# A change to a kernel

A Trainium2 kernel in raw Bass for eight cores. Each change is traced through the code before it is run; then its result is given, and at the end why.

## The inputs

The reference program's inputs, by name, type and shape, before any split over the cores:

~~~text
x: float32 [16, 512, 256]
adj: float32 [16, 512, 512]
nodemask: float32 [16, 512]
L0_gnn_Wq_w: float32 [256, 256]
L0_gnn_Wq_b: float32 [256]
L0_gnn_Wk_w: float32 [256, 256]
L0_gnn_Wk_b: float32 [256]
L0_gnn_Wv_w: float32 [256, 256]
L0_gnn_Wv_b: float32 [256]
L1_gnn_Wqk: float32 [256, 512]
L1_gnn_Wv: float32 [256, 256]
~~~

## The kernel

This version passes the check below. Parts that the changes do not touch are left out, as marked.

~~~python
from contextlib import ExitStack
import numpy as np
import concourse.bass as bass
from concourse import mybir
F32 = mybir.dt.float32
F32R = mybir.dt.float32r
ALU = mybir.AluOpType
ACT = mybir.ActivationFunctionType
AX_X = mybir.AxisListType.X
CORES = 8
P = 128
LN_EPS = 1e-5
DMA = 16
class Graph:
    def __init__(self, number):
        self.number = number
    def count(self, per, k):
        return self.number * per + k
def graph_layers_kernel(nc, x, adj, adjT, nodemask, wq_cols, wk, wvT, bv, wqkT, wv1, out):
    B, N, D = x.shape
    T = N // P
    KD = D // P
    VC = D + 2
    C_BK = KD * (D + 1)
    C_MASK = C_BK + KD
    INV_SCALE = 1.0 / float(D) ** 0.5
    WARM_UPS = 19
# ... lines 28 to 32 left out
    first, second = Graph(0), Graph(1)
    with ExitStack() as ctx:
        def sb(name, shape, dt=F32):
            return ctx.enter_context(nc.sbuf_tensor(name, shape, dt))
        def sem(name):
            return ctx.enter_context(nc.semaphore(name))
        def f32(t):
            return t.bitcast(F32)
        ps = ctx.enter_context(nc.psum_tensor("ps", [P, 8, 512], F32))
        BANK_WARM, BANK_BIAS, BANK_BQBK, BANK_M0, BANK_M1 = 5, 4, 0, 6, 1
        BANK_TR = 0
        BANK_SPROJ = (2, 6)
        BANK_S2PROJ = (6, 2)
        BANK_V = (4, 5, 6, 7)
        BANK_S = (2, 3, 4, 5)
        BANK_PV = (0, 2, 3, 1)
        BANK_S2 = ((4, 5, 6, 7), (5, 6, 0, 2))
        BANK_V2 = ((4, 1, 3, 2), (5, 6, 4, 0))
        BANK_SMALL = 7
        m1_psum_rows = ps[:, BANK_M1, :].rearrange("p (k d) -> p k d", k=KD)
        def small(n, col, width):
            at = n.number * 256 + col
            return ps[:, BANK_SMALL, at:at + width]
        MAX_COL, SUM_COL = P, P + 8
        def score_bank(t):
            return ps[:, BANK_S[t]]
        def v2_tile(n, t):
            return ps[:, BANK_V2[n.number][t], 0:D]
        ident, ones, neg_half = sb("ident", [P, P]), sb("ones", [P, P]), sb("neg_half", [P, T])
        wk_sb, wq_sb = sb("wk_sb", [P, KD * D]), sb("wq_sb", [P, C_MASK + B * T])
        wk_rows = wk_sb[:].rearrange("p (k d) -> p k d", k=KD)
        wq_bq = wq_sb[:, 0:C_BK].rearrange("p (k d) -> p k d", k=KD)
        bk_col, mask_col = wq_sb[:, C_BK:C_MASK], wq_sb[:, C_MASK:C_MASK + B * T]
        mask_scaled = sb("mask_scaled", [P, B, T])
        bqbk_1, bqbk_col = sb("bqbk_1", [P, 1]), sb("bqbk_col", [P, 1])
        wvT_sb, wqkT_sb, wv1_sb = sb("wvT_sb", [P, KD, D]), sb("wqkT_sb", [P, 2 * KD, D]), sb("wv1_sb", [P, KD, D])
        bv_all = sb("bv_all", [P, D])
        M0h, M0l = sb("M0h", [P, KD, D], F32R), sb("M0l", [P, KD, D], F32R)
        wqkh, wqkl = sb("wqkh", [P, 2 * KD, D], F32R), sb("wqkl", [P, 2 * KD, D], F32R)
        M1h, M1l = sb("M1h", [P, KD, D], F32R), sb("M1l", [P, KD, D], F32R)
        Wvh, Wvl = sb("Wvh", [P, KD, VC], F32R), sb("Wvl", [P, KD, VC], F32R)
        W1h, W1l = sb("W1h", [P, KD, D], F32R), sb("W1l", [P, KD, D], F32R)
        sbias, bqbk = sb("sbias", [P, KD]), sb("bqbk", [P, 1])
        x_in = [sb(f"x_in{i}", [P, T, D]) for i in range(B)]
        adjT_in = [sb(f"adjT_in{i}", [P, T, N]) for i in range(B)]
        adj_in = [sb(f"adj_in{i}", [P, T, N]) for i in range(B)]
        mask_all = [sb(f"mask_all{i}", [P, N]) for i in range(B)]
        x1 = [sb(f"x1_{i}", [P, T, D]) for i in range(B)]
        hT = [(sb(f"hTh{i}", [P, KD, N], F32R), sb(f"hTl{i}", [P, KD, N], F32R)) for i in range(B)]
        h2T = [(sb("h2Th0", [P, KD, N], F32R), sb("h2Tl0", [P, KD, N], F32R)), hT[0]]
        soft = [sb(f"soft{i}", [P, T]) for i in range(B)]
        xn, xn2 = sb("xn", [P, T, D]), sb("xn2", [P, T, D])
# ... lines 85 to 87 left out
        e_row = sb("e_row", [P, T])
# ... lines 89 to 96 left out
        w_products = sb("w_products", [P, T, N])
        w_log = [sb(f"w_log{i}", [P, T]) for i in range(B)]
        max4, neg_max4, neg_max = sb("max4", [T, 1]), sb("neg_max4", [T, P]), sb("neg_max", [P, 1])
        w_exp, w_sum, w_inv = sb("w_exp", [P, T]), sb("w_sum", [P, 1]), sb("w_inv", [P, 1])
        sv = sb("sv", [P, T, D])
        x_landed = [[sem(f"x_landed0{part}") for part in "ab"], [sem("x_landed1")]]
        adjT_landed = [sem(f"adjT_landed{i}") for i in range(B)]
        adj_landed = [sem(f"adj_landed{i}") for i in range(B)]
        mask_landed = [sem(f"mask_landed{i}") for i in range(B)]
        w0_landed, wqk_landed = sem("w0_landed"), sem("wqk_landed")
        wv_landed, wv1_landed, bv_landed = sem("wv_landed"), sem("wv1_landed"), sem("bv_landed")
        ones_ready, const_ready, v_ones = sem("ones_ready"), sem("const_ready"), sem("v_ones")
        mask_ready, bqbk_ready = sem("mask_ready"), sem("bqbk_ready")
        m0_psum, m0h_ready, m0_ready = sem("m0_psum"), sem("m0h_ready"), sem("m0_ready")
        wvh_ready, wvcol_ready, wv_ready = sem("wvh_ready"), sem("wvcol_ready"), sem("wv_ready")
        bias_psum, bias_ready = sem("bias_psum"), sem("bias_ready")
        wqkh_ready, wqkl_ready = sem("wqkh_ready"), sem("wqkl_ready")
        m1_psum, m1h_ready, m1_ready = sem("m1_psum"), sem("m1h_ready"), sem("m1_ready")
        w1h_ready, w1_ready = sem("w1h_ready"), sem("w1_ready")
# ... lines 116 to 121 left out
        v_psum, vh_ready, vl_ready, e_ready = sem("v_psum"), sem("vh_ready"), sem("vl_ready"), sem("e_ready")
# ... lines 123 to 136 left out
        y_by_pool, y_by_dve, stored = sem("y_by_pool"), sem("y_by_dve"), sem("stored")
        X_PARTS, HALVES, TILES1 = (slice(0, 2), slice(2, 4)), (1, 0), (2, 3, 0, 1)
        DVE_XN1 = T - 1
        ACT_XN2 = T // 2
        block = ctx.enter_context(nc.Block())
        @block.sync
        def _(sp):
            sp.dma_start(x_in[0][:, X_PARTS[1]], x_rows[0][:, X_PARTS[1]]).then_inc(x_landed[0][1], DMA)
            sp.wait_ge(const_ready, 3)
            sp.dma_start(wq_sb[:], wq_cols).then_inc(w0_landed, DMA)
            sp.wait_ge(x_landed[0][1], DMA)
            sp.dma_start(wvT_sb[:], wvT.rearrange("(k p) d -> p k d", p=P)).then_inc(wv_landed, DMA)
            sp.dma_start(x_in[1][:], x_rows[1]).then_inc(x_landed[1][0], DMA)
            sp.dma_start(wqkT_sb[:], wqkT.rearrange("(k p) d -> p k d", p=P)).then_inc(wqk_landed, DMA)
            sp.dma_start(bv_all[:], bv.rearrange("(a d) -> a d", a=1).to_broadcast([P, D])).then_inc(bv_landed, DMA)
            sp.dma_start(adjT_in[0][:], adjT_rows[0]).then_inc(adjT_landed[0], DMA)
            for i in range(B):
                if i > 0:
                    sp.dma_start(wv1_sb[:], wv1.rearrange("(k p) d -> p k d", p=P)).then_inc(wv1_landed, DMA)
                    sp.dma_start(adjT_in[i][:], adjT_rows[i]).then_inc(adjT_landed[i], DMA)
                sp.dma_start(mask_all[i][:], nodemask[i:i + 1, :].to_broadcast([P, N])).then_inc(mask_landed[i], DMA)
                sp.dma_start(adj_in[i][:], adj_rows[i]).then_inc(adj_landed[i], DMA)
            stores = 0
            def store(n, tiles):
                sp.dma_start(out_rows[n.number, :, tiles], x1[n.number][:, tiles]).then_inc(stored, DMA)
                return stores + 1
            for tiles in slice(0, 2), slice(2, 3), slice(3, 4):
                sp.wait_ge(y_by_pool, tiles.stop)
                stores = store(first, tiles)
            for tiles in slice(0, 2), slice(2, 3), slice(3, 4):
                sp.wait_ge(y_by_dve, tiles.stop)
                stores = store(second, tiles)
            sp.wait_ge(stored, stores * DMA)
        @block.gpsimd
        def _(pool):
            def power(ve, rstd, var_sem, var_done, rstd_sem):
                pool.wait_ge(var_sem, var_done)
                nc.gpsimd.tensor_tensor(rstd[:], ve[:], neg_half[:], ALU.pow).then_inc(rstd_sem, 1)
            def power_half(half, tiles):
                pool.wait_ge(var1_half, half + 1)
                nc.gpsimd.tensor_tensor(rstd1[:, tiles], ve1[:, tiles], neg_half[:, tiles], ALU.pow).then_inc(rstd1_half, 1)
            def add_value_bias(n):
                nc.gpsimd.tensor_tensor(x_in[n.number][:], x_in[n.number][:],
                                        bv_all[:].rearrange("p (o d) -> p o d", o=1).to_broadcast([P, T, D]),
                                        ALU.add).then_inc(xbv_ready, 1)
            def mask_adjacency(n):
                pool.wait_ge(adj_landed[n.number], DMA)
                pool.wait_ge(mask_landed[n.number], DMA)
                for t in range(T):
                    adj_t = adj_in[n.number][:, t]
                    nc.gpsimd.tensor_tensor(adj_t, adj_t, mask_all[n.number][:], ALU.mult).then_inc(adjm_ready, 1)
            def add_residual(n, t):
                pool.wait_ge(sv_ready, t + 1)
                x1_t = x1[n.number][:, t]
                nc.gpsimd.tensor_tensor(x1_t, sv[:, t], x1_t, ALU.add).then_inc(y_by_pool, 1)
            nc.gpsimd.memset(ones[:], 1.0).then_inc(ones_ready, 1)
            nc.gpsimd.memset(ident[:], 0.0).then_inc(const_ready, 1)
            nc.gpsimd.memset(neg_half[:], -0.5).then_inc(const_ready, 1)
            pool.wait_ge(const_ready, 2)
            nc.gpsimd.affine_select(out=ident[:], in_=ident[:], compare_op=ALU.not_equal, fill=1.0, base=0,
                                    pattern=[[-1, P]], channel_multiplier=1).then_inc(const_ready, 1)
            for half, part in enumerate(HALVES):
                power_half(half, X_PARTS[part])
            power(ve1, rstd1, var1, 1, rstd1_ready)
            pool.wait_ge(bv_landed, DMA)
            pool.wait_ge(xn_by_dve, DVE_XN1)
            pool.wait_ge(xn_by_act, T - DVE_XN1)
            pool.wait_ge(wqkl_ready, 1)
            add_value_bias(first)
            pool.wait_ge(xn_by_act, T - DVE_XN1 + T)
            add_value_bias(second)
            power(ve2, rstd2, var2, 1, rstd2_ready)
            pool.wait_ge(xn2_by_dve, T - ACT_XN2)
            mask_adjacency(first)
            mask_adjacency(second)
            power(ve2, rstd2, var2, 2, rstd2_ready)
            for t in range(T):
                add_residual(first, t)
        @block.scalar
        def _(act):
            def normalise1(n, t):
                act.wait_ge(nmr1_ready, n.count(1, 1))
                nc.scalar.activation(xn[:, t], x_in[n.number][:, t], ACT.Identity, bias=nmr1[:, t:t + 1],
                                     scale=rstd1[:, t:t + 1]).then_inc(xn_by_act, 1)
            def normalise2(n):
                act.wait_ge(nmr2_ready, n.count(1, 1))
                for t in range(ACT_XN2):
                    nc.scalar.activation(xn2[:, t], x1[n.number][:, t], ACT.Identity, bias=nmr2[:, t:t + 1],
                                         scale=rstd2[:, t:t + 1]).then_inc(xn2_by_act, 1)
            def hT_high(n, k):
                act.wait_ge(hT_psum, n.count(KD, k + 1))
                nc.scalar.activation(hT[n.number][0][:, k], ps[:, BANK_TR + k], ACT.Relu).then_inc(hTh_ready, 1)
            def sT_high(n, k):
                act.wait_ge(sT_psum, n.count(KD, k + 1))
                nc.scalar.activation(sTh[:, k], ps[:, BANK_SPROJ[n.number] + k], ACT.Identity, bias=sbias[:, k:k + 1]
                                     ).then_inc(sTh_ready, 1)
            def v_high(n, pair):
                act.wait_ge(v_psum, n.count(T, 2 * pair + 2))
                tiles, banks = slice(2 * pair, 2 * pair + 2), slice(BANK_V[2 * pair], BANK_V[2 * pair] + 2)
                nc.scalar.activation(vh[:, tiles, 0:D], ps[:, banks, 0:D], ACT.Identity).then_inc(vh_ready, 1)
            def exp_scores(n, t):
                act.wait_ge(s_psum, n.count(T, t + 1))
                act.wait_ge(e_ready, n.count(2, t // 2 + 1))
                nc.scalar.activation(score_bank(t), score_bank(t), ACT.Exp, bias=e_row[:, t:t + 1]).then_inc(exp_ready, 1)
            def P_high(n, t):
                act.wait_ge(p_ready, n.count(T, t + 1))
                nc.scalar.activation(Ph[:, t], score_bank(t), ACT.Identity).then_inc(ph_ready, 1)
            def h2T_high(n, k):
                act.wait_ge(h2T_psum, n.count(KD, k + 1))
                nc.scalar.activation(h2T[n.number][0][:, k], ps[:, BANK_TR + k], ACT.Relu).then_inc(h2Th_ready, 1)
            def s2T_high(n, k):
                act.wait_ge(s2T_psum, n.count(KD, k + 1))
                nc.scalar.activation(s2Th[:, k], ps[:, BANK_S2PROJ[n.number] + k], ACT.Identity).then_inc(s2Th_ready, 1)
            def exp_w(n):
                act.wait_ge(negmax_ready, n.count(1, 1))
                nc.scalar.activation(w_exp[:], w_log[n.number][:], ACT.Exp, bias=neg_max[:], accum_out=w_sum[:]
                                     ).then_inc(wexp_ready, 1)
            def softmax(n):
                act.wait_ge(winv_ready, n.count(1, 1))
                nc.scalar.activation(soft[n.number][:], w_exp[:], ACT.Copy, scale=w_inv[:]).then_inc(soft_ready, 1)
            def softmax_v(n, t):
                act.wait_ge(soft_ready, n.count(1, 1))
                act.wait_ge(v2_psum[n.number], t + 1)
                nc.scalar.activation(sv[:, t], v2_tile(n, t), ACT.Copy, scale=soft[n.number][:, t:t + 1]
                                     ).then_inc(sv_ready, 1)
            nc.scalar.dma_start(x_in[0][:, X_PARTS[0]], x_rows[0][:, X_PARTS[0]]).then_inc(x_landed[0][0], DMA)
            act.wait_ge(const_ready, 3)
            nc.scalar.dma_start(wk_sb[:], wk).then_inc(w0_landed, DMA)
            normalise1(first, TILES1[3])
            act.wait_ge(m0_psum, 1)
            nc.scalar.activation(M0h[:], ps[:, BANK_M0:BANK_M0 + KD, 0:D], ACT.Identity).then_inc(m0h_ready, 1)
            hT_high(first, 0)
            hT_high(first, 1)
            act.wait_ge(wv_landed, DMA)
            nc.scalar.activation(Wvh[:, :, 0:D], wvT_sb[:], ACT.Identity).then_inc(wvh_ready, 1)
            act.wait_ge(bias_ready, 1)
            sT_high(first, 0)
            sT_high(first, 1)
            act.wait_ge(wqk_landed, DMA)
            nc.scalar.activation(wqkh[:], wqkT_sb[:], ACT.Identity).then_inc(wqkh_ready, 1)
            normalise1(second, 0)
            v_high(first, 0)
            normalise1(second, 1)
# ... lines 280 to 291 left out
            P_high(first, 3)
            act.wait_ge(m1_psum, 1)
            nc.scalar.activation(M1h[:], m1_psum_rows, ACT.Identity).then_inc(m1h_ready, 1)
            sT_high(second, 0)
            sT_high(second, 1)
# ... lines 297 to 326 left out
        def _(dve):
            def stats(n, t):
                nc.vector.bn_stats(st1[:, t], x_in[n.number][:, t]).then_inc(stats1, 1)
            def variance(st, mom, ve, stats_sem, stats_done, mom_sem, mom_done, var_sem):
                dve.wait_ge(stats_sem, stats_done)
                nc.vector.tensor_tensor(mom[:, 0], st[:, :, 1], st[:, :, 4], ALU.add).then_inc(mom_sem, 1)
                nc.vector.tensor_tensor(mom[:, 1], st[:, :, 1], st[:, :, 4], ALU.subtract).then_inc(mom_sem, 1)
                nc.vector.scalar_tensor_tensor(out=mom[:, 2], in0=st[:, :, 2], scalar=D * LN_EPS, in1=st[:, :, 5],
                                               op0=ALU.add, op1=ALU.add).then_inc(mom_sem, 1)
                dve.wait_ge(mom_sem, mom_done + 2)
                nc.vector.scalar_tensor_tensor(out=mom[:, 3], in0=mom[:, 1], scalar=0.25, in1=mom[:, 1],
                                               op0=ALU.mult, op1=ALU.mult).then_inc(mom_sem, 1)
                dve.wait_ge(mom_sem, mom_done + 4)
                nc.vector.scalar_tensor_tensor(out=ve, in0=mom[:, 2], scalar=1.0 / D, in1=mom[:, 3],
                                               op0=ALU.mult, op1=ALU.add).then_inc(var_sem, 1)
            def variance1_half(half, tiles):
                variance(st1[:, tiles], mom1[:, :, tiles], ve1[:, tiles], stats1, 2 * half + 2, moments1, 4 * half, var1_half)
            def variance1_second():
                variance(st1[:], mom1[:], ve1[:], stats1, 2 * T, moments1, 8, var1)
            def variance2(n):
                variance(st2[:], mom2[:], ve2[:], stats2, n.count(T, T), moments2, 4 * n.number, var2)
            def neg_mean_rstd(mom, rstd, nmr, rstd_sem, rstd_done, nmr_sem):
                dve.wait_ge(rstd_sem, rstd_done)
                nc.vector.scalar_tensor_tensor(out=nmr[:], in0=mom[:, 0], scalar=-0.5, in1=rstd[:],
                                               op0=ALU.mult, op1=ALU.mult).then_inc(nmr_sem, 1)
            def normalise2(n):
                dve.wait_ge(nmr2_ready, n.count(1, 1))
                for t in range(ACT_XN2, T):
                    nc.vector.tensor_scalar(xn2[:, t], x1[n.number][:, t], rstd2[:, t:t + 1], nmr2[:, t:t + 1],
                                            ALU.mult, ALU.add).then_inc(xn2_by_dve, 1)
            def relu_low(high, low, k, high_sem, low_sem, n):
                dve.wait_ge(high_sem, n.count(KD, k + 1))
                nc.vector.scalar_tensor_tensor(out=low[:, k], in0=ps[:, BANK_TR + k], scalar=0.0, in1=f32(high[:, k]),
                                               op0=ALU.max, op1=ALU.subtract).then_inc(low_sem, 1)
            def hT_low(n, k):
                relu_low(*hT[n.number], k, hTh_ready, hTl_ready, n)
            def h2T_low(n, k):
                relu_low(*h2T[n.number], k, h2Th_ready, h2Tl_ready, n)
            def sT_low(n, k):
                dve.wait_ge(sTh_ready, n.count(KD, k + 1))
                nc.vector.scalar_tensor_tensor(out=sTl[:, k], in0=ps[:, BANK_SPROJ[n.number] + k], scalar=sbias[:, k:k + 1],
                                               in1=f32(sTh[:, k]), op0=ALU.add, op1=ALU.subtract
                                               ).then_inc(sTl_ready, 1)
            def s2T_low(n, k):
                dve.wait_ge(s2Th_ready, n.count(KD, k + 1))
                nc.vector.tensor_tensor(s2Tl[:, k], ps[:, BANK_S2PROJ[n.number] + k], f32(s2Th[:, k]), ALU.subtract
                                        ).then_inc(s2Tl_ready, 1)
            def v_low(n, pair):
                tiles, banks = slice(2 * pair, 2 * pair + 2), slice(BANK_V[2 * pair], BANK_V[2 * pair] + 2)
                dve.wait_ge(vh_ready, n.count(2, pair + 1))
                nc.vector.tensor_tensor(vl[:, tiles], ps[:, banks, 0:D], f32(vh[:, tiles, 0:D]), ALU.subtract
                                        ).then_inc(vl_ready, 1)
                nc.vector.tensor_scalar(e_row[:, tiles], ps[:, banks, D], bqbk[:], None, ALU.add).then_inc(e_ready, 1)
            def weigh(n, t):
                dve.wait_ge(exp_ready, n.count(T, t + 1))
                if t == 0:
                    dve.wait_ge(adjT_landed[n.number], DMA)
                nc.vector.tensor_tensor(score_bank(t), score_bank(t), adjT_in[n.number][:, t], ALU.mult).then_inc(p_ready, 1)
            def P_low(n, t):
                dve.wait_ge(ph_ready, n.count(T, t + 1))
                nc.vector.tensor_tensor(Pl[:, t], score_bank(t), f32(Ph[:, t]), ALU.subtract).then_inc(pl_ready, 1)
            def residual(n, t):
                bank = BANK_PV[t]
                dve.wait_ge(pv_psum, n.count(T, t + 1))
                nc.vector.reciprocal(row_inv[:, t:t + 1], ps[:, bank, D:D + 1]).then_inc(inv_ready, 1)
                dve.wait_ge(inv_ready, n.count(T, t + 1))
                dve.wait_ge(xbv_ready, n.count(1, 1))
                nc.vector.scalar_tensor_tensor(out=x1[n.number][:, t], in0=ps[:, bank, 0:D],
                                               scalar=row_inv[:, t:t + 1], in1=x_in[n.number][:, t],
                                               op0=ALU.mult, op1=ALU.add).then_inc(x1_ready, 1)
                dve.wait_ge(x1_ready, n.count(T, t + 1))
                nc.vector.bn_stats(st2[:, t], x1[n.number][:, t]).then_inc(stats2, 1)
            def row_score(n, t):
                dve.wait_ge(s2_psum, n.count(T, t + 1))
                dve.wait_ge(adjm_ready, n.count(T, t + 1))
                dve.wait_ge(mask_ready, 1)
                nc.vector.tensor_tensor_reduce(out=w_products[:, t], in0=ps[:, BANK_S2[n.number][t]],
                                               in1=adj_in[n.number][:, t], scale=mask_scaled[:, n.number, t:t + 1], scalar=0.0,
                                               op0=ALU.mult, op1=ALU.add, accum_out=w_log[n.number][:, t:t + 1]
                                               ).then_inc(w_ready, 1)
            def tile_maxima(n):
                dve.wait_ge(wlogT_psum, n.count(1, 1))
                nc.vector.tensor_reduce(max4[:], small(n, 0, P)[0:T], AX_X, ALU.max).then_inc(max4_ready, 1)
                dve.wait_ge(max4_ready, n.count(1, 1))
                nc.vector.tensor_scalar(neg_max4[:], small(n, 0, P)[0:T], max4[:], -1.0, ALU.max, ALU.mult
                                        ).then_inc(negmax4_ready, 1)
            def maximum(n):
                dve.wait_ge(max_psum, n.count(1, 1))
                nc.vector.tensor_reduce(neg_max[:], small(n, MAX_COL, T), AX_X, ALU.min).then_inc(negmax_ready, 1)
            def inverse_sum(n):
                dve.wait_ge(sum_psum, n.count(1, 1))
                nc.vector.reciprocal(w_inv[:], small(n, SUM_COL, 1)).then_inc(winv_ready, 1)
# ... lines 419 to 422 left out
            def normalise_first(t):
                nc.vector.tensor_scalar(xn[:, t], x_in[0][:, t], mean1[:, t:t + 1], rstd1[:, t:t + 1],
                                        ALU.subtract, ALU.mult).then_inc(xn_by_dve, 1)
            for half, part in enumerate(HALVES):
                tiles = X_PARTS[part]
                dve.wait_ge(x_landed[0][part], DMA)
                for t in range(tiles.start, tiles.stop):
                    stats(first, t)
                variance1_half(half, tiles)
                nc.vector.tensor_scalar(mean1[:, tiles], mom1[:, 0, tiles], 0.5, None, ALU.mult).then_inc(mean1_ready, 1)
            dve.wait_ge(rstd1_half, 1)
            dve.wait_ge(mean1_ready, 2)
            normalise_first(TILES1[0])
            normalise_first(TILES1[1])
            dve.wait_ge(rstd1_half, 2)
            nc.vector.scalar_tensor_tensor(out=nmr1[:, TILES1[3]:TILES1[3] + 1], in0=mom1[:, 0, TILES1[3]:TILES1[3] + 1],
                                           scalar=-0.5, in1=rstd1[:, TILES1[3]:TILES1[3] + 1],
                                           op0=ALU.mult, op1=ALU.mult).then_inc(nmr1_ready, 1)
            normalise_first(TILES1[2])
            dve.wait_ge(m0h_ready, 1)
            nc.vector.tensor_tensor(M0l[:], ps[:, BANK_M0:BANK_M0 + KD, 0:D], f32(M0h[:]), ALU.subtract
                                    ).then_inc(m0_ready, 1)
            hT_low(first, 0)
            hT_low(first, 1)
            dve.wait_ge(w0_landed, 2 * DMA)
            nc.vector.tensor_tensor(bqbk_1[:], bk_col[:, 1:2], wq_bq[:, 1, D:D + 1], ALU.mult).then_inc(bqbk_ready, 1)
            dve.wait_ge(m0_psum, 1)
            nc.vector.tensor_copy(Wvh[:, :, D], ps[:, BANK_M0:BANK_M0 + KD, D]).then_inc(wvcol_ready, 1)
            dve.wait_ge(bqbk_ready, 1)
            nc.vector.scalar_tensor_tensor(out=bqbk_col[:], in0=wq_bq[:, 0, D:D + 1], scalar=bk_col[:, 0:1],
                                           in1=bqbk_1[:], op0=ALU.mult, op1=ALU.add).then_inc(bqbk_ready, 1)
            dve.wait_ge(wvcol_ready, 1)
            nc.vector.tensor_tensor(Wvl[:, :, D], ps[:, BANK_M0:BANK_M0 + KD, D], f32(Wvh[:, :, D]), ALU.subtract
                                    ).then_inc(wv_ready, 1)
            dve.wait_ge(bias_psum, 1)
            nc.vector.tensor_copy(sbias[:], ps[:, BANK_BIAS, 0:KD]).then_inc(bias_ready, 1)
            dve.wait_ge(wvh_ready, 1)
            nc.vector.tensor_tensor(Wvl[:, :, 0:D], wvT_sb[:], f32(Wvh[:, :, 0:D]), ALU.subtract).then_inc(wv_ready, 1)
            dve.wait_ge(x_landed[1][0], DMA)
            stats(second, 0)
            stats(second, 1)
            stats(second, 2)
            stats(second, 3)
            dve.wait_ge(bias_psum, 2)
            nc.vector.tensor_copy(bqbk[:], ps[:, BANK_BQBK, 0:1]).then_inc(bias_ready, 1)
            variance1_second()
            sT_low(first, 0)
            neg_mean_rstd(mom1, rstd1, nmr1, rstd1_ready, 1, nmr1_ready)
            sT_low(first, 1)
            dve.wait_ge(wqkh_ready, 1)
            nc.vector.tensor_tensor(wqkl[:], wqkT_sb[:], f32(wqkh[:]), ALU.subtract).then_inc(wqkl_ready, 1)
            v_low(first, 0)
            v_low(first, 1)
            weigh(first, 0)
# ... lines 477 to 485 left out
            dve.wait_ge(m1h_ready, 1)
            nc.vector.tensor_tensor(M1l[:], m1_psum_rows, f32(M1h[:]), ALU.subtract).then_inc(m1_ready, 1)
            sT_low(second, 0)
            sT_low(second, 1)
            for t in range(T):
                residual(first, t)
            variance2(first)
            dve.wait_ge(wv1_landed, DMA)
            nc.vector.tensor_copy(W1h[:], wv1_sb[:]).then_inc(w1h_ready, 1)
            v_low(second, 0)
# ... lines 496 to 513 left out
            dve.wait_ge(w1h_ready, 1)
            nc.vector.tensor_tensor(W1l[:], wv1_sb[:], f32(W1h[:]), ALU.subtract).then_inc(w1_ready, 1)
            row_score(first, 0)
            neg_mean_rstd(mom2, rstd2, nmr2, rstd2_ready, 2, nmr2_ready)
# ... lines 518 to 534 left out
            for t in range(T):
                dve.wait_ge(v2_psum[second.number], t + 1)
                x1_t = x1[second.number][:, t]
                nc.vector.scalar_tensor_tensor(out=x1_t, in0=v2_tile(second, t), scalar=soft[second.number][:, t:t + 1],
                                               in1=x1_t, op0=ALU.mult, op1=ALU.add).then_inc(y_by_dve, 1)
        @block.tensor
        def _(pe):
            HIGH, LOW = 0, 1
            def accumulate(out_ap, pairs, begins=True, ends=True):
                for i, (stationary, moving) in enumerate(pairs):
                    mm = nc.tensor.matmul(out_ap, stationary, moving, start=begins and i == 0,
                                          stop=ends and i == len(pairs) - 1)
                return mm
            def transposed(src, done):
                for k in range(KD):
                    for t in range(T):
                        mm = nc.tensor.transpose(ps[:, BANK_TR + k, t * P:(t + 1) * P], src[:, t, k * P:(k + 1) * P],
                                                 ident[:])
                    mm.then_inc(done, 1)
            def transpose_first_h():
                for i, t in enumerate(TILES1):
                    if i < DVE_XN1:
                        pe.wait_ge(xn_by_dve, i + 1)
                    else:
                        pe.wait_ge(xn_by_act, i + 1 - DVE_XN1)
                    for k in range(KD):
                        mm = nc.tensor.transpose(ps[:, BANK_TR + k, t * P:(t + 1) * P], xn[:, t, k * P:(k + 1) * P],
                                                 ident[:])
                        if i == T - 1:
                            mm.then_inc(hT_psum, 1)
            def transpose_second_h():
                pe.wait_ge(xn_by_act, T - DVE_XN1 + T)
                transposed(xn, hT_psum)
            def transpose_h2(n):
                pe.wait_ge(xn2_by_act, n.count(ACT_XN2, ACT_XN2))
                pe.wait_ge(xn2_by_dve, n.count(T - ACT_XN2, T - ACT_XN2))
                transposed(xn2, h2T_psum)
            def project(n, weight, h, bank, high_sem, low_sem, done, by_block):
                (wh, wl), (hh, hl) = weight, h
                def high(k, q, **ends):
                    cols = slice(k * P, (k + 1) * P)
                    accumulate(ps[:, bank + k], [(wh[:, q, cols], hh[:, q]), (wl[:, q, cols], hh[:, q])],
                               begins=q == 0, ends=False)
                def low(k):
                    cols = slice(k * P, (k + 1) * P)
                    accumulate(ps[:, bank + k], [(wh[:, q, cols], hl[:, q]) for q in range(KD)], begins=False
                               ).then_inc(done, 1)
                if by_block:
                    pe.wait_ge(high_sem, n.count(KD, 2))
                    for k in range(KD):
                        high(k, 0)
                        high(k, 1)
                        if k == 0:
                            pe.wait_ge(low_sem, n.count(KD, 2))
                        low(k)
                    return
                pe.wait_ge(high_sem, n.count(KD, 1))
                for k in range(KD):
                    high(k, 0)
                pe.wait_ge(high_sem, n.count(KD, 2))
                for k in range(KD):
                    high(k, 1)
                pe.wait_ge(low_sem, n.count(KD, 2))
                for k in range(KD):
                    low(k)
            def values(n, t):
                rows_t = slice(t * P, (t + 1) * P)
                hh, hl = hT[n.number]
                accumulate(ps[:, BANK_V[t], 0:VC],
                           [pair for q in range(KD) for pair in ((hh[:, q, rows_t], Wvh[:, q]),
                                                                 (hh[:, q, rows_t], Wvl[:, q]),
                                                                 (hl[:, q, rows_t], Wvh[:, q]))]).then_inc(v_psum, 1)
            def scores(n, t):
                rows_t = slice(t * P, (t + 1) * P)
                hh, hl = hT[n.number]
                if t == 0:
                    pe.wait_ge(sTh_ready, n.count(KD, KD))
                    pe.wait_ge(sTl_ready, n.count(KD, 1))
                    accumulate(ps[:, BANK_S[t]], [(sTh[:, q, rows_t], h[:, q]) for q in range(KD) for h in (hh, hl)],
                               ends=False)
                    pe.wait_ge(sTl_ready, n.count(KD, KD))
                    accumulate(ps[:, BANK_S[t]], [(sTl[:, q, rows_t], hh[:, q]) for q in range(KD)], begins=False
                               ).then_inc(s_psum, 1)
                    return
                if t == 2:
                    pe.wait_ge(e_ready, n.count(2, 1))
                accumulate(ps[:, BANK_S[t]],
                           [pair for q in range(KD) for pair in ((sTh[:, q, rows_t], hh[:, q]),
                                                                 (sTh[:, q, rows_t], hl[:, q]),
                                                                 (sTl[:, q, rows_t], hh[:, q]))]).then_inc(s_psum, 1)
            def high_rows(n, t):
                rows_t = slice(t * P, (t + 1) * P)
                bank = ps[:, BANK_PV[t], 0:VC]
                for j in range(T):
                    if t == 0:
                        pe.wait_ge(ph_ready, n.count(T, j + 1))
                    accumulate(bank, [(Ph[:, j, rows_t], vh[:, j])], begins=j == 0, ends=False)
                    accumulate(bank[:, 0:D], [(Ph[:, j, rows_t], vl[:, j])], begins=False, ends=False)
            def low_rows(n, t):
                rows_t = slice(t * P, (t + 1) * P)
                bank = ps[:, BANK_PV[t], 0:VC]
                for j in range(T):
                    if t == 0:
                        pe.wait_ge(pl_ready, n.count(T, j + 1))
                    mm = accumulate(bank, [(Pl[:, j, rows_t], vh[:, j])], begins=False, ends=j == T - 1)
                mm.then_inc(pv_psum, 1)
            def weighted_values(n, last_bank_sem):
                pe.wait_ge(vl_ready, n.count(2, 2))
                high_rows(n, 0)
                pe.wait_ge(pl_ready, n.count(T, 1))
                high_rows(n, 1)
                low_rows(n, 0)
                low_rows(n, 1)
                high_rows(n, 2)
                low_rows(n, 2)
                pe.wait_ge(last_bank_sem, 1)
                high_rows(n, 3)
                low_rows(n, 3)
            def scores2(n, tiles):
                hh, hl = h2T[n.number]
                waits = tiles[0] == 0
                for q in range(KD):
                    if waits:
# ... lines 658 to 664 left out
                    for t in tiles:
# ... lines 666 to 668 left out
                        if q == KD - 1:
                            mm.then_inc(s2_psum, 1)
            def values2(n, t):
                rows_t = slice(t * P, (t + 1) * P)
                hh, hl = h2T[n.number]
                accumulate(v2_tile(n, t),
                           [pair for q in range(KD) for pair in ((hh[:, q, rows_t], W1h[:, q]),
                                                                 (hh[:, q, rows_t], W1l[:, q]),
                                                                 (hl[:, q, rows_t], W1h[:, q]))]).then_inc(v2_psum[n.number], 1)
            def values2_beside(n, t, between):
                rows_t = slice(t * P, (t + 1) * P)
                hh, hl = h2T[n.number]
                for q in range(KD):
                    mm = accumulate(v2_tile(n, t), [(hh[:, q, rows_t], W1h[:, q]), (hh[:, q, rows_t], W1l[:, q]),
                                                    (hl[:, q, rows_t], W1h[:, q])], begins=q == 0, ends=q == KD - 1)
                    if q == 0:
                        between()
                mm.then_inc(v2_psum[n.number], 1)
            def log_weights_transposed(n):
                pe.wait_ge(w_ready, n.count(T, T))
                nc.tensor.transpose(small(n, 0, P)[0:T], w_log[n.number][:], ident[:]).then_inc(wlogT_psum, 1)
            def maxima_to_all(n):
                pe.wait_ge(negmax4_ready, n.count(1, 1))
                nc.tensor.transpose(small(n, MAX_COL, T), neg_max4[:], ident[0:T, 0:T]).then_inc(max_psum, 1)
            def sum_to_all(n):
                pe.wait_ge(wexp_ready, n.count(1, 1))
                nc.tensor.matmul(small(n, SUM_COL, 1), ones[:], w_sum[:], start=True, stop=True).then_inc(sum_psum, 1)
            def warm_up(times):
                for _ in range(times):
                    nc.tensor.matmul(ps[:, BANK_WARM, 0:P], ones[:], ones[:], start=True, stop=True)
            pe.wait_ge(ones_ready, 1)
            warm_up(WARM_UPS)
            pe.wait_ge(w0_landed, 2 * DMA)
            for k in range(KD):
                mm = accumulate(ps[:, BANK_M0 + k, 0:D + 1],
                                [(wk_rows[:, q, k * P:(k + 1) * P], wq_bq[:, q]) for q in range(KD)])
            mm.then_inc(m0_psum, 1)
            pe.wait_ge(const_ready, 3)
            transpose_first_h()
            def score_bias():
                for k in range(KD):
                    mm = accumulate(ps[:, BANK_BIAS, k:k + 1],
                                    [(wq_bq[:, q, k * P:(k + 1) * P], bk_col[:, q:q + 1]) for q in range(KD)])
                mm.then_inc(bias_psum, 1)
            def project_s(n):
                project(n, (M0h, M0l), hT[n.number], BANK_SPROJ[n.number], hTh_ready, hTl_ready, sT_psum,
                        n is second)
            def project_s2(n):
                project(n, (M1h, M1l), h2T[n.number], BANK_S2PROJ[n.number], h2Th_ready, h2Tl_ready, s2T_psum,
                        True)
            score_bias()
            pe.wait_ge(m0_ready, 1)
            project_s(first)
            pe.wait_ge(bqbk_ready, 2)
            nc.tensor.matmul(ps[:, BANK_BQBK, 0:1], ones[:], bqbk_col[:], start=True, stop=True
                             ).then_inc(bias_psum, 1)
            pe.wait_ge(wv_ready, 2)
            pe.wait_ge(bias_ready, 1)
            values(first, 0)
            values(first, 1)
            values(first, 2)
            values(first, 3)
            scores(first, 0)
            scores(first, 1)
            pe.wait_ge(bias_ready, 2)
            transpose_second_h()
            scores(first, 2)
            scores(first, 3)
            pe.wait_ge(e_ready, 2)
            project_s(second)
            pe.wait_ge(wqkl_ready, 1)
            for k in range(KD):
                cols = slice(k * P, (k + 1) * P)
                mm = accumulate(m1_psum_rows[:, k],
                                [pair for q in range(KD) for pair in ((wqkh[:, KD + q, cols], wqkh[:, q]),
                                                                      (wqkh[:, KD + q, cols], wqkl[:, q]),
                                                                      (wqkl[:, KD + q, cols], wqkh[:, q]))])
            mm.then_inc(m1_psum, 1)
            pe.wait_ge(v_ones, 1)
            weighted_values(first, m1_ready)
# ... lines 749 to 758 left out
            scores(second, 3)
            pe.wait_ge(e_ready, second.count(2, 2))
            project_s2(first)
            weighted_values(second, m1_ready)
# ... lines 763 to 785 left out
def kernel(x, adj, nodemask, L0_gnn_Wq_w, L0_gnn_Wq_b, L0_gnn_Wk_w, L0_gnn_Wk_b, L0_gnn_Wv_w, L0_gnn_Wv_b,
# ... lines 787 to 789 left out
    def by_partition(a):
        return np.swapaxes(np.reshape(a, (-1, P, a.shape[-1])), 0, 1)
    graphs = x.shape[0] // CORES
    wq_bq = np.concatenate([by_partition(L0_gnn_Wq_w), by_partition(L0_gnn_Wq_b[:, None])], axis=2)
# ... lines 794 to 802 left out
        wq_cols = np.concatenate([np.reshape(a, (P, -1)) for a in (wq_bq, bk, mask)], axis=1)
# ... lines 804 to 807 left out
    ins = [nc.dram_tensor(name, a.shape, F32, kind="ExternalInput").ap() for name, a in in_maps[0].items()]
    out = nc.dram_tensor("out", in_maps[0]["x"].shape, F32, kind="ExternalOutput").ap()
# ... lines 810 to 813 left out
~~~

## The check

Each version is built for the chip and then run in the instruction-level simulator with its race detector on. The run must end, and the outputs must be finite and agree with the reference within bounds. A version can fail by a data race, a semaphore race, a deadlock, NaN or inf, wrong values, a read of memory that it has not written, or a refusal by the build. The simulator fills memory that was never written with NaN and refuses most reads of bytes that still belong to an earlier tile.

## Change 1, to the kernel above

~~~diff
--- before.py
+++ after.py
@@ -39,7 +39,7 @@
         def f32(t):
             return t.bitcast(F32)
         ps = ctx.enter_context(nc.psum_tensor("ps", [P, 8, 512], F32))
-        BANK_WARM, BANK_BIAS, BANK_BQBK, BANK_M0, BANK_M1 = 5, 4, 0, 6, 1
+        BANK_WARM, BANK_BIAS, BANK_M0, BANK_M1 = 5, 4, 6, 1
         BANK_TR = 0
         BANK_SPROJ = (2, 6)
         BANK_S2PROJ = (6, 2)
@@ -72,7 +72,8 @@
         M1h, M1l = sb("M1h", [P, KD, D], F32R), sb("M1l", [P, KD, D], F32R)
         Wvh, Wvl = sb("Wvh", [P, KD, VC], F32R), sb("Wvl", [P, KD, VC], F32R)
         W1h, W1l = sb("W1h", [P, KD, D], F32R), sb("W1l", [P, KD, D], F32R)
-        sbias, bqbk = sb("sbias", [P, KD]), sb("bqbk", [P, 1])
+        bias_cols = sb("bias_cols", [P, KD + 1])
+        sbias, bqbk = bias_cols[:, 0:KD], bias_cols[:, KD:KD + 1]
         x_in = [sb(f"x_in{i}", [P, T, D]) for i in range(B)]
         adjT_in = [sb(f"adjT_in{i}", [P, T, N]) for i in range(B)]
         adj_in = [sb(f"adj_in{i}", [P, T, N]) for i in range(B)]
@@ -103,7 +104,7 @@
         adjT_landed = [sem(f"adjT_landed{i}") for i in range(B)]
         adj_landed = [sem(f"adj_landed{i}") for i in range(B)]
         mask_landed = [sem(f"mask_landed{i}") for i in range(B)]
-        w0_landed, wqk_landed = sem("w0_landed"), sem("wqk_landed")
+        wq_landed, wk_landed, wqk_landed = sem("wq_landed"), sem("wk_landed"), sem("wqk_landed")
         wv_landed, wv1_landed, bv_landed = sem("wv_landed"), sem("wv1_landed"), sem("bv_landed")
         ones_ready, const_ready, v_ones = sem("ones_ready"), sem("const_ready"), sem("v_ones")
         mask_ready, bqbk_ready = sem("mask_ready"), sem("bqbk_ready")
@@ -143,7 +144,7 @@
         def _(sp):
             sp.dma_start(x_in[0][:, X_PARTS[1]], x_rows[0][:, X_PARTS[1]]).then_inc(x_landed[0][1], DMA)
             sp.wait_ge(const_ready, 3)
-            sp.dma_start(wq_sb[:], wq_cols).then_inc(w0_landed, DMA)
+            sp.dma_start(wq_sb[:], wq_cols).then_inc(wq_landed, DMA)
             sp.wait_ge(x_landed[0][1], DMA)
             sp.dma_start(wvT_sb[:], wvT.rearrange("(k p) d -> p k d", p=P)).then_inc(wv_landed, DMA)
             sp.dma_start(x_in[1][:], x_rows[1]).then_inc(x_landed[1][0], DMA)
@@ -223,6 +224,9 @@
                 for t in range(ACT_XN2):
                     nc.scalar.activation(xn2[:, t], x1[n.number][:, t], ACT.Identity, bias=nmr2[:, t:t + 1],
                                          scale=rstd2[:, t:t + 1]).then_inc(xn2_by_act, 1)
+            def M0_high(k):
+                act.wait_ge(m0_psum, k + 1)
+                nc.scalar.activation(M0h[:, k], ps[:, BANK_M0 + k, 0:D], ACT.Identity).then_inc(m0h_ready, 1)
             def hT_high(n, k):
                 act.wait_ge(hT_psum, n.count(KD, k + 1))
                 nc.scalar.activation(hT[n.number][0][:, k], ps[:, BANK_TR + k], ACT.Relu).then_inc(hTh_ready, 1)
@@ -261,12 +265,12 @@
                                      ).then_inc(sv_ready, 1)
             nc.scalar.dma_start(x_in[0][:, X_PARTS[0]], x_rows[0][:, X_PARTS[0]]).then_inc(x_landed[0][0], DMA)
             act.wait_ge(const_ready, 3)
-            nc.scalar.dma_start(wk_sb[:], wk).then_inc(w0_landed, DMA)
+            nc.scalar.dma_start(wk_sb[:], wk).then_inc(wk_landed, DMA)
             normalise1(first, TILES1[3])
-            act.wait_ge(m0_psum, 1)
-            nc.scalar.activation(M0h[:], ps[:, BANK_M0:BANK_M0 + KD, 0:D], ACT.Identity).then_inc(m0h_ready, 1)
             hT_high(first, 0)
+            M0_high(0)
             hT_high(first, 1)
+            M0_high(1)
             act.wait_ge(wv_landed, DMA)
             nc.scalar.activation(Wvh[:, :, 0:D], wvT_sb[:], ACT.Identity).then_inc(wvh_ready, 1)
             act.wait_ge(bias_ready, 1)
@@ -358,6 +362,10 @@
                 dve.wait_ge(high_sem, n.count(KD, k + 1))
                 nc.vector.scalar_tensor_tensor(out=low[:, k], in0=ps[:, BANK_TR + k], scalar=0.0, in1=f32(high[:, k]),
                                                op0=ALU.max, op1=ALU.subtract).then_inc(low_sem, 1)
+            def M0_low(k):
+                dve.wait_ge(m0h_ready, k + 1)
+                nc.vector.tensor_tensor(M0l[:, k], ps[:, BANK_M0 + k, 0:D], f32(M0h[:, k]), ALU.subtract
+                                        ).then_inc(m0_ready, 1)
             def hT_low(n, k):
                 relu_low(*hT[n.number], k, hTh_ready, hTl_ready, n)
             def h2T_low(n, k):
@@ -376,7 +384,7 @@
                 dve.wait_ge(vh_ready, n.count(2, pair + 1))
                 nc.vector.tensor_tensor(vl[:, tiles], ps[:, banks, 0:D], f32(vh[:, tiles, 0:D]), ALU.subtract
                                         ).then_inc(vl_ready, 1)
-                nc.vector.tensor_scalar(e_row[:, tiles], ps[:, banks, D], bqbk[:], None, ALU.add).then_inc(e_ready, 1)
+                nc.vector.tensor_scalar(e_row[:, tiles], ps[:, banks, D], bqbk, None, ALU.add).then_inc(e_ready, 1)
             def weigh(n, t):
                 dve.wait_ge(exp_ready, n.count(T, t + 1))
                 if t == 0:
@@ -439,23 +447,22 @@
                                            scalar=-0.5, in1=rstd1[:, TILES1[3]:TILES1[3] + 1],
                                            op0=ALU.mult, op1=ALU.mult).then_inc(nmr1_ready, 1)
             normalise_first(TILES1[2])
-            dve.wait_ge(m0h_ready, 1)
-            nc.vector.tensor_tensor(M0l[:], ps[:, BANK_M0:BANK_M0 + KD, 0:D], f32(M0h[:]), ALU.subtract
-                                    ).then_inc(m0_ready, 1)
-            hT_low(first, 0)
-            hT_low(first, 1)
-            dve.wait_ge(w0_landed, 2 * DMA)
+            dve.wait_ge(wq_landed, DMA)
             nc.vector.tensor_tensor(bqbk_1[:], bk_col[:, 1:2], wq_bq[:, 1, D:D + 1], ALU.mult).then_inc(bqbk_ready, 1)
-            dve.wait_ge(m0_psum, 1)
-            nc.vector.tensor_copy(Wvh[:, :, D], ps[:, BANK_M0:BANK_M0 + KD, D]).then_inc(wvcol_ready, 1)
             dve.wait_ge(bqbk_ready, 1)
             nc.vector.scalar_tensor_tensor(out=bqbk_col[:], in0=wq_bq[:, 0, D:D + 1], scalar=bk_col[:, 0:1],
                                            in1=bqbk_1[:], op0=ALU.mult, op1=ALU.add).then_inc(bqbk_ready, 1)
+            hT_low(first, 0)
+            M0_low(0)
+            M0_low(1)
+            hT_low(first, 1)
+            dve.wait_ge(m0_psum, KD)
+            nc.vector.tensor_copy(Wvh[:, :, D], ps[:, BANK_M0:BANK_M0 + KD, D]).then_inc(wvcol_ready, 1)
             dve.wait_ge(wvcol_ready, 1)
             nc.vector.tensor_tensor(Wvl[:, :, D], ps[:, BANK_M0:BANK_M0 + KD, D], f32(Wvh[:, :, D]), ALU.subtract
                                     ).then_inc(wv_ready, 1)
-            dve.wait_ge(bias_psum, 1)
-            nc.vector.tensor_copy(sbias[:], ps[:, BANK_BIAS, 0:KD]).then_inc(bias_ready, 1)
+            dve.wait_ge(bias_psum, 2)
+            nc.vector.tensor_copy(bias_cols[:], ps[:, BANK_BIAS, 0:KD + 1]).then_inc(bias_ready, 1)
             dve.wait_ge(wvh_ready, 1)
             nc.vector.tensor_tensor(Wvl[:, :, 0:D], wvT_sb[:], f32(Wvh[:, :, 0:D]), ALU.subtract).then_inc(wv_ready, 1)
             dve.wait_ge(x_landed[1][0], DMA)
@@ -463,8 +470,6 @@
             stats(second, 1)
             stats(second, 2)
             stats(second, 3)
-            dve.wait_ge(bias_psum, 2)
-            nc.vector.tensor_copy(bqbk[:], ps[:, BANK_BQBK, 0:1]).then_inc(bias_ready, 1)
             variance1_second()
             sT_low(first, 0)
             neg_mean_rstd(mom1, rstd1, nmr1, rstd1_ready, 1, nmr1_ready)
@@ -569,7 +574,7 @@
                 pe.wait_ge(xn2_by_act, n.count(ACT_XN2, ACT_XN2))
                 pe.wait_ge(xn2_by_dve, n.count(T - ACT_XN2, T - ACT_XN2))
                 transposed(xn2, h2T_psum)
-            def project(n, weight, h, bank, high_sem, low_sem, done, by_block):
+            def project(n, weight, h, bank, high_sem, low_sem, done, by_block, weight_sem=None):
                 (wh, wl), (hh, hl) = weight, h
                 def high(k, q, **ends):
                     cols = slice(k * P, (k + 1) * P)
@@ -588,12 +593,12 @@
                             pe.wait_ge(low_sem, n.count(KD, 2))
                         low(k)
                     return
-                pe.wait_ge(high_sem, n.count(KD, 1))
-                for k in range(KD):
-                    high(k, 0)
-                pe.wait_ge(high_sem, n.count(KD, 2))
-                for k in range(KD):
-                    high(k, 1)
+                for q in range(KD):
+                    if weight_sem is not None:
+                        pe.wait_ge(weight_sem, q + 1)
+                    pe.wait_ge(high_sem, n.count(KD, q + 1))
+                    for k in range(KD):
+                        high(k, q)
                 pe.wait_ge(low_sem, n.count(KD, 2))
                 for k in range(KD):
                     low(k)
@@ -698,30 +703,27 @@
                     nc.tensor.matmul(ps[:, BANK_WARM, 0:P], ones[:], ones[:], start=True, stop=True)
             pe.wait_ge(ones_ready, 1)
             warm_up(WARM_UPS)
-            pe.wait_ge(w0_landed, 2 * DMA)
+            pe.wait_ge(wq_landed, DMA)
             for k in range(KD):
-                mm = accumulate(ps[:, BANK_M0 + k, 0:D + 1],
-                                [(wk_rows[:, q, k * P:(k + 1) * P], wq_bq[:, q]) for q in range(KD)])
-            mm.then_inc(m0_psum, 1)
+                mm = accumulate(ps[:, BANK_BIAS, k:k + 1],
+                                [(wq_bq[:, q, k * P:(k + 1) * P], bk_col[:, q:q + 1]) for q in range(KD)])
+            mm.then_inc(bias_psum, 1)
             pe.wait_ge(const_ready, 3)
             transpose_first_h()
-            def score_bias():
-                for k in range(KD):
-                    mm = accumulate(ps[:, BANK_BIAS, k:k + 1],
-                                    [(wq_bq[:, q, k * P:(k + 1) * P], bk_col[:, q:q + 1]) for q in range(KD)])
-                mm.then_inc(bias_psum, 1)
-            def project_s(n):
+            pe.wait_ge(bqbk_ready, 2)
+            nc.tensor.matmul(ps[:, BANK_BIAS, KD:KD + 1], ones[:], bqbk_col[:], start=True, stop=True
+                             ).then_inc(bias_psum, 1)
+            pe.wait_ge(wk_landed, DMA)
+            for k in range(KD):
+                accumulate(ps[:, BANK_M0 + k, 0:D + 1],
+                           [(wk_rows[:, q, k * P:(k + 1) * P], wq_bq[:, q]) for q in range(KD)]).then_inc(m0_psum, 1)
+            def project_s(n, weight_sem=None):
                 project(n, (M0h, M0l), hT[n.number], BANK_SPROJ[n.number], hTh_ready, hTl_ready, sT_psum,
-                        n is second)
+                        n is second, weight_sem)
             def project_s2(n):
                 project(n, (M1h, M1l), h2T[n.number], BANK_S2PROJ[n.number], h2Th_ready, h2Tl_ready, s2T_psum,
                         True)
-            score_bias()
-            pe.wait_ge(m0_ready, 1)
-            project_s(first)
-            pe.wait_ge(bqbk_ready, 2)
-            nc.tensor.matmul(ps[:, BANK_BQBK, 0:1], ones[:], bqbk_col[:], start=True, stop=True
-                             ).then_inc(bias_psum, 1)
+            project_s(first, m0_ready)
             pe.wait_ge(wv_ready, 2)
             pe.wait_ge(bias_ready, 1)
             values(first, 0)
@@ -730,7 +732,6 @@
             values(first, 3)
             scores(first, 0)
             scores(first, 1)
-            pe.wait_ge(bias_ready, 2)
             transpose_second_h()
             scores(first, 2)
             scores(first, 3)
~~~

### Trace

1. Inventory of the diff, in order.
- `BANK_BQBK` (bank 0) goes.
- `sbias` and `bqbk` become slices of one `bias_cols` [P, KD+1].
- `w0_landed` splits into `wq_landed` (SP) and `wk_landed` (ACT).
- ACT: the whole-M0 copy becomes `M0_high(k)`, interleaved with `hT_high`.
- DVE: `M0_low(k)`; `bqbk` passed without `[:]`; the bqbk products move ahead of `hT_low`; the `Wvh` column waits `m0_psum` KD; one copy of 3 columns after `bias_psum` 2; the second bias copy goes.
- PE: `project` gains `weight_sem`; order is now bias (bank 4, columns 0:2), transposes, bqbk matmul (bank 4, column 2), M0 with one increment per k, project; the `bias_ready` 2 wait goes.

2. Shapes. `bk_col[:, 1:2]` and `m0_ready` per k fit KD = 2. `bias_cols` is [P, 3]; the source `ps[:, BANK_BIAS, 0:KD + 1]` is also [P, 3]. `sbias[:, k:k + 1]` slices an access pattern, as `bk_col[:, q:q+1]` does on a slice of `wq_sb`. `bqbk` is [P, 1] fp32 from partition 0. DVE may read PSUM and write SBUF. Growth is nil: 3 columns replace 2 + 1.

3. DMA waits. PE waits `wq_landed` 16, then reads only `wq_bq` and `bk_col`, both in `wq_sb`. `wk_rows` is first read after `pe.wait_ge(wk_landed, DMA)`. DVE reads `bk_col` and `wq_bq` after `wq_landed` 16. Each semaphore has one DMA, so 16 means every byte landed. No visible reader touches `wk_sb` elsewhere. The writer of `mask_scaled` is left out.

4. Does the start flag of the bqbk matmul hurt columns 0:2 of bank 4? The Trainium skill (PSUM) says `first_mm` clears the bank's bits, not its data. Column 0 receives q=0 and q=1 and is finished; column 1 likewise; then column 2 gets its single matmul. No group is open at any later start, so the three values stay. No engine reads bank 4 between: the only reader waits `bias_psum` 2, which comes from the bqbk matmul. TensorE matmuls complete in program order (Trainium skill, TensorE), so 2 covers all of them.

5. Reuse of bank 4. `values(first, 0)` writes bank 4 after `pe.wait_ge(bias_ready, 1)`, whose increment is on the copy of all 3 columns. One increment suffices now, and the printed code has no wait for 2 left. Other waits on `bias_ready` may exist only in left-out lines.

6. Who orders `bqbk` before its reader? `e_row` reads it in `v_low`, which waits `vh_ready`; ACT's `v_high` waited `v_psum`; PE waited `bias_ready` 1 first. The chain closes the same-engine read-after-write. `sbias` is read by ACT after `bias_ready` 1, and by DVE's `sT_low` after `sTh_ready`, which follows it.

7. Removed wait before `transpose_second_h`. It protected bank 0 from the old bqbk read. Do earlier readers of banks 0 and 1 remain ordered? `project_s(first)` waits `hTh_ready` 1 and 2 and `low_sem` 2, covering `hT_high` and `hT_low` for both k. Nothing else on the printed path reads those banks. Closed.

8. Banks 0 and 1 during the first transposes. On the last tile k=0 raises `hT_psum` to 1 while k=1 still writes bank 1; ACT reads bank 0. `hT_high(first, 1)` needs 2. The bqbk matmul that follows goes to bank 4, so it cannot collide with these reads.

9. Banks 6 and 7. PE finishes bank 6, `m0_psum`=1, then writes bank 7 while `M0_high(0)` reads bank 6: different banks. `M0_high(1)` waits 2 and reads bank 7. `M0_low(0)` waits `m0h_ready` 1 and reads bank 6, possibly beside `M0_high(1)` on bank 7. `M0_low(1)` waits 2. The later `Wvh[:, :, D]` copy spans both banks, but `m0h_ready` 2 has already been seen, so ACT has left them. The `Wvl` column waits `wvcol_ready` 1.
   PE rewrites 6 and 7 in `values(first, 2)` and `(first, 3)`, after `wv_ready` 2 and `m0_ready` 2. Both `wv_ready` increments follow on the strict-FIFO DVE: column first, then the `0:D` part. All readers are done.

10. Does the first project trip read only finished weights? q=0: waits `m0_ready` 1 and `hTh_ready` 1, then k=0 and k=1 read `wh[:, 0, cols]`, `wl[:, 0, cols]`, `hh[:, 0]`. `M0_high(0)` and `M0_low(0)` write exactly index 0. q=1: waits 2 and 2, reads index 1. Start is true only at q=0, in banks 2 and 3, one group each. `low` reads `wh` for both q and `hl` after `hTl_ready` 2. `begins=q == 0` is right for each k. Second graph: `n is second` takes the block path with `weight_sem` None.

11. Deadlock walk.
- PE bias: needs `wq_landed`. Transposes: need `xn_by_dve` 1, 2, 3 and `xn_by_act` 1. DVE posts `nmr1_ready` 1 before its third tile, so ACT's `normalise1` runs.
- PE `bqbk_ready` 2: DVE reaches both products after the third tile, with only `wq_landed` and its own semaphore ahead. They precede `hT_low`, so no wait on ACT stands in front.
- PE M0: `wk_landed`, whose DMA ACT issued before its compute. Then `m0_psum` 1, 2.
- ACT: hT0, M0_0, hT1, M0_1. `hT_psum` is already 2 before M0. DVE: hT_low 0, M0_low 0, M0_low 1, hT_low 1, each following its ACT partner.
- PE project: `m0_ready` 2, `hTl_ready` 2; neither producer waits for project. DVE then needs `bias_psum` 2, already posted, and `wvh_ready`, which ACT gives after `wv_landed` and before its `bias_ready` wait. No cycle.

12. Moved reads in SBUF. `bqbk_1` is read after `bqbk_ready` 1; `bqbk_col` by PE after 2. `nmr1` is rewritten by `neg_mean_rstd` after DVE waited `hTh_ready`, which follows ACT's `normalise1(first, ...)` on a FIFO queue. Pool's rewrite of `rstd1` waits `var1`, posted after that same point. `xn` for the second graph is written by ACT after `hT_psum` 2.

13. Semaphore counts. `m0_psum`, `m0h_ready`, `m0_ready`, `bias_psum` and `bqbk_ready` each have one incrementing engine working in order, and thresholds 1 or 2 name one increment each.

14. Weighing. No fault followed from any step. The riskiest new access is the combined read of bank 4 with its single release to `values(first, 0)`; `dve.wait_ge(bias_psum, 2)` and `pe.wait_ge(bias_ready, 1)` close it. The per-block M0 traffic in banks 6 and 7 is closed by `m0_psum` k+1 and `m0h_ready` k+1. The remaining doubt lies in left-out lines. The forecast is a pass.

Verdict before the run: it passes the check (chance of passing: 92 in 100).

### Result

The version passed the check. It also gave the right result on a Trainium2 chip.

## Why change 1 passed

A near version failed with a data race:

~~~text
PsumBankConflict: PSUM bank conflict (core 0): PE WRITE(ps) and the earlier DVE READ(ps) both use PSUM bank 5, partitions 0-31, and nothing orders them: the earlier instruction is DVE instruction #39 and engine PE is only synchronized with DVE instructions through #34.
Prior Instruction I-323 : DVE TensorCopy wait:S[bias_psum]>=2 out=[dt.float32@bqbk_set:[[1, 128], [1, 1]]] in=[dt.float32@ps_set+2560:[[4096, 128], [1, 1]]]  update:S[bias_ready]++1
[cut]
~~~

From that version to this one (the hunks that bear on the fault; 2 others are left out):

~~~diff
--- before.py
+++ after.py
@@ -40,5 +40,5 @@
             return t.bitcast(F32)
         ps = ctx.enter_context(nc.psum_tensor("ps", [P, 8, 512], F32))
-        BANK_WARM, BANK_BIAS, BANK_BQBK, BANK_M0, BANK_M1 = 5, 4, 5, 6, 1
+        BANK_WARM, BANK_BIAS, BANK_M0, BANK_M1 = 5, 4, 6, 1
         BANK_TR = 0
         BANK_SPROJ = (2, 6)
@@ -461,6 +462,6 @@
             nc.vector.tensor_tensor(Wvl[:, :, D], ps[:, BANK_M0:BANK_M0 + KD, D], f32(Wvh[:, :, D]), ALU.subtract
                                     ).then_inc(wv_ready, 1)
-            dve.wait_ge(bias_psum, 1)
-            nc.vector.tensor_copy(sbias[:], ps[:, BANK_BIAS, 0:KD]).then_inc(bias_ready, 1)
+            dve.wait_ge(bias_psum, 2)
+            nc.vector.tensor_copy(bias_cols[:], ps[:, BANK_BIAS, 0:KD + 1]).then_inc(bias_ready, 1)
             dve.wait_ge(wvh_ready, 1)
             nc.vector.tensor_tensor(Wvl[:, :, 0:D], wvT_sb[:], f32(Wvh[:, :, 0:D]), ALU.subtract).then_inc(wv_ready, 1)
@@ -470,6 +471,4 @@
             stats(second, 2)
             stats(second, 3)
-            dve.wait_ge(bias_psum, 2)
-            nc.vector.tensor_copy(bqbk[:], ps[:, BANK_BQBK, 0:1]).then_inc(bias_ready, 1)
             variance1_second()
             sT_low(first, 0)
@@ -713,5 +712,5 @@
             transpose_first_h()
             pe.wait_ge(bqbk_ready, 2)
-            nc.tensor.matmul(ps[:, BANK_BQBK, 0:1], ones[:], bqbk_col[:], start=True, stop=True
+            nc.tensor.matmul(ps[:, BANK_BIAS, KD:KD + 1], ones[:], bqbk_col[:], start=True, stop=True
                              ).then_inc(bias_psum, 1)
             pe.wait_ge(wk_landed, DMA)
@@ -734,5 +733,4 @@
             scores(first, 0)
             scores(first, 1)
-            pe.wait_ge(bias_ready, 2)
             transpose_second_h()
             scores(first, 2)
~~~

The easiest break was the scratch bank of the bqbk product, because PE soon refills banks 4 to 7 in `values(first, t)`.

In the near version `BANK_BQBK` was 5. DVE read it in a second copy, placed after the four `stats(second, ...)`. PE reached `values(first, 1)`, which writes bank 5, after only `pe.wait_ge(wv_ready, 2)` and `pe.wait_ge(bias_ready, 1)`. Its `pe.wait_ge(bias_ready, 2)` came later, before `transpose_second_h()`.

The message fits. Offset 2560 is 5 × 512, so the reader is the bqbk copy, DVE #39. Counting back over four `stats` gives #34, the `Wvl[:, :, 0:D]` subtract that raises `wv_ready` to 2. The PE writer is cut from the message; it is likely `values(first, 1)`.

This version puts the product in bank 4, column `KD`. One copy, `ps[:, BANK_BIAS, 0:KD + 1]`, follows `dve.wait_ge(bias_psum, 2)` and makes the only printed `bias_ready` increment. So `pe.wait_ge(bias_ready, 1)` covers every read of bank 4, and bank 5 has no DVE read before `values(first, 1)`.

The rule, from the message and the Trainium skill's PSUM page: two engines' accesses to one bank and quadrant must be ordered, whatever their columns. The near version on a chip: not run; that page predicts a possible `PSUM_COLLISION`.

The shared bank is sound because both bias groups are finished before the third start flag, which clears bits and not data.

The trace in hindsight. The forecast was right. Step 5 decided it: the one `bias_ready` increment sits on the copy of all 3 columns, before PE refills bank 4. Step 4 supplied the other half, with `bias_psum` 2 and the start flag that keeps columns 0:2.



The pass and the chip run agree with the trace on the operand `bqbk` without `[:]`, on three results in one bank, and on the order of the DVE queue. Steps 3 and 5 noted the left-out writer of `mask_scaled` and possible left-out waits on `bias_ready`; the build and the ended run show that neither broke.

To carry over. When a small matmul result moves to another PSUM bank or its copy out is merged or moved, find the next TensorE write to that bank and check that the count PE waits for before it covers the last read of the bank, and that no accumulation group is open there when the new start flag is issued.
